# A change to a kernel

A Trainium2 kernel in raw Bass. Each change is traced through the code before it is run; then its result is given, and at the end why.

## The inputs

From the reference program:

~~~python
kernel_name = 'mk_seq_postln_d1_jaxref_r8_0e5d3e'
~~~

The reference program's inputs, by name, type and shape:

~~~text
L0_attn_x: float32 [4, 512, 128]
L0_attn_wq: float32 [128, 128]
L0_attn_wk: float32 [128, 128]
L0_attn_wv: float32 [128, 128]
L0_attn_wgq: float32 [128, 64]
L0_attn_wgk: float32 [128, 64]
L0_attn_wgv: float32 [128, 64]
L0_attn_r_out_w: float32 [64, 128]
L0_attn_gate_local_w: float32 [16, 8]
L0_attn_gate_remote_w: float32 [16, 8]
L0_attn_w_out: float32 [128, 128]
L0_ffn_W1: float32 [8, 128, 512]
L0_ffn_b1: float32 [8, 512]
L0_ffn_W2: float32 [8, 512, 128]
L0_ffn_b2: float32 [8, 128]
~~~

## The kernel

This version passes the check below. Parts that the changes do not touch are left out, as marked.

~~~python
from contextlib import ExitStack
import concourse.bass as bass
from concourse import mybir
ALU = mybir.AluOpType
ACT = mybir.ActivationFunctionType
AX = mybir.AxisListType
F32 = mybir.dt.float32
BF16 = mybir.dt.bfloat16
I32 = mybir.dt.int32
U32 = mybir.dt.uint32
P = 128
NEG = -1.0e30
# ... lines 13 to 15 left out
):
    NB, S, D = x.shape
    H, HD = gate_l.shape
    LD = wgq.shape[1]
    LH = LD // HD
    W = 32
# ... lines 22 to 25 left out
    VG = W * 2 + 2 * 16
    E, _, F = W1.shape
    FC = F // P
    KT_ = S // P
    T = NB * KT_
# ... lines 31 to 36 left out
    SEG = seg.shape[0] // E
    XW = D + 1
    EARLY = T - KT_
    FULL = (EARLY * P - E * (P - 1) + P - 1) // P
    HEAD = FULL - 1
    WR = 3
    TS = 40
    GT = P // TS
    TT = -(-E // GT)
    LAST = (T * P + E * (P - TS - 1)) // P
    NT2 = LAST - FULL
    ENTRIES = NT2 + 1
    SLOTS = LAST + 1
    ORDER = [1, 2, 3, 0, 4, 5, 6, 7]
    with ExitStack() as ctx:
        def sb(name, shape, dt=F32):
            return ctx.enter_context(nc.sbuf_tensor(name, shape, dt))
        def bank(name, dt=F32):
            return ctx.enter_context(nc.psum_tensor(name, [P, 512], dt))
        def sem(name):
            return ctx.enter_context(nc.semaphore(name))
# ... lines 58 to 63 left out
        ident = sb("ident", [P, P])
        warm = sb("warm", [1, 1])
        spare = sb("spare", [P, 512], BF16)
        half = sb("half", [P, 2])
# ... lines 68 to 107 left out
        before = sb("before", [P, P], BF16)
# ... lines 109 to 125 left out
        tail_table = sb("tail_table", [1, E], I32)
# ... lines 127 to 140 left out
        table = sb("table", [1, ENTRIES, 4], I32)
        bound_table = sb("bound_table", [1, 2], I32)
# ... lines 143 to 150 left out
        share = sb("share", [E, E, TS])
        fsum = sb("fsum", [P, FULL, D])
        w1f = sb("w1f", [P, WR, 2, F])
        w1a, w1b, w2a, w2b = (sb(n, [P, F]) for n in ("w1a", "w1b", "w2a", "w2b"))
        xs = sb("xs", [P, D])
        xsT = sb("xsT", [P, P])
        ha = sb("ha", [P, FC, P])
        hb = sb("hb", [P, FC, P])
        hc = sb("hc", [P, FC, P])
        xb = sb("xb", [P, D])
        ysum = sb("ysum", [P, D])
        y2 = sb("y2", [P, FULL, D])
# ... lines 163 to 167 left out
        xt = sb("xt", [P, TT, XW])
        xTt = sb("xTt", [P, E, TS])
        ysT = sb("ysT", [P, E, TS])
        y2t = sb("y2t", [P, TT, D])
        st2t = sb("st2t", [P, TT, 6])
        mv2t = sb("mv2t", [P, TT, 2])
        rstd2t = sb("rstd2t", [P, TT])
        yot = sb("yot", [P, TT, D])
        bS = [ctx.enter_context(nc.psum_tensor(f"bS{j}", [P, 1024], F32)) for j in range(2)]
        own = [bS[j][:].rearrange("p (z c) -> p z c", c=256)[:, 0:4:3, :] for j in range(2)]
        bT = bank("bT")
        bV = bank("bV")
# ... lines 180 to 188 stand in the diff
        wk_in, wq_in, wgq_in, wg_in, wv_in, wo_in, g_in = (
            sem(n) for n in ("wk_in", "wq_in", "wgq_in", "wg_in", "wv_in", "wo_in", "g_in"))
        gmat_ok = sem("gmat_ok")
# ... lines 192 to 228 left out
        placed = sem("placed")
        scattered = sem("scattered")
        scattered_late = sem("scattered_late")
        w1f_in = [sem(f"w1f_in{j}") for j in range(WR)]
        full_ok = sem("full_ok")
        jrow_ok = sem("jrow_ok")
        ranked = sem("ranked")
# ... lines 236 to 243 stand in the diff
        w1a_ok = sem("w1a_ok")
        w1b_ok = sem("w1b_ok")
        tail_in = [sem(f"tail_in{t}") for t in range(TT)]
        tail_up = sem("tail_up")
        tail_out = sem("tail_out")
# ... lines 249 to 255 left out
        tail_bn2 = sem("tail_bn2")
# ... lines 257 to 262 left out
        tails_ok = sem("tails_ok")
        table_ok = sem("table_ok")
# ... lines 265 to 272 left out
        xT_out = sem("xT_out")
        up_a = sem("up_a")
        up_b = sem("up_b")
# ... lines 276 to 280 left out
        y_ok = sem("y_ok")
        bn1 = sem("bn1")
        bn2 = sem("bn2")
        yo_ok = sem("yo_ok")
        out_in = sem("out_in")
        rs_eps = sem("rs_eps")
        rs_ok = sem("rs_ok")
# ... lines 288 to 293 left out
        def behind_remote(t):
            b, k = divmod(t, KT_)
            u = [("G", b + 1)] if k == 2 and b + 1 < NB else []
            if k == 1 and 2 <= b < NB:
                u.append(("R", b - 2))
            return u
        def behind_weighing(t):
            b, k = divmod(t, KT_)
            u = {0: [("K", b + 1)], 1: [("GQ", b + 1)]}.get(k, []) if b + 1 < NB else []
# ... lines 303 to 310 left out
        for use in (first_uses + early_uses + [("V", 0)] + others(0)
                    + [u for t in range(1, T + 3) for u in [("R", NB - 2)] * (t == T - 1) + [("V", t)] * (t < T) + others(t)]):
            pj[use] = len(pj)
        early_bank = {("WT", 0): bS[0][:, 0:512], ("WG", 0): bS[0][:, 512:1024], ("K", 0): bT, ("Q", 0): bS[1][:, 0:512], ("GQ", 0): bV, ("G", 0): bL}
        block = ctx.enter_context(nc.Block())
        def load_table(eng, tab, entries, ready, most, least=0):
            eng.wait_ge(ready, 1)
            return [eng.value_load(tab[0:1, i:i + 1], min_val=least, max_val=most) for i in entries]
        rows1, experts1 = table1[:, 0, :], table1[:, 1, :]
        def load_bound(eng):
            return load_table(eng, bound_table, [0], table_ok, LAST, FULL + 1)[0]
        def entry_of(k):
            return nc.s_assert_within(k - FULL, 0, NT2 - 1,
                                      skip_runtime_bounds_check_because="the loop ends at the table's last entry")
        def first_expert(eng, name):
# ... lines 326 to 335 stand in the diff
            return eng.tensor_tensor(
                dst, src.unsqueeze(1).to_broadcast([src.shape[0], n, src.shape[1]]),
                mask.unsqueeze(2).to_broadcast([src.shape[0], n, src.shape[1]]), ALU.mult)
        @block.sync
        def _(sp):
            xr = x.rearrange("b (k p) d -> b p k d", p=P)
            def load_x(b):
                sp.dma_start(x_tok[:, b * KT_:(b + 1) * KT_, :], xr[b]).then_inc(x_in[b], 16)
            load_x(0)
            for dst, src, s in ((wv_s[:], wv, wv_in), (wgq_s[:, 0:LD], wgq, wgq_in),
# ... lines 346 to 349 left out
                sp.dma_start(dst, src).then_inc(s, 16)
            load_x(1)
            sp.dma_start(b2q[:], b2).then_inc(b2q_in, 16)
            sp.dma_start(b1r[:], b1.rearrange("e (c p) -> (e c) p", p=P)).then_inc(b_in, 16)
            sp.wait_ge(pad_ok, 1)
            sp.dma_start(seg.rearrange("(e s) w -> s e w", e=E)[0:P, :, :],
                         padrows[:].unsqueeze(1).to_broadcast([P, E, XW])).then_inc(padded, 16)
            for t in range(T):
                sp.wait_ge(exped[1], t + 1)
                if t < NB - 2:
                    load_x(t + 2)
# ... lines 361 to 368 stand in the diff
            def load_full_weights(j):
                if j >= WR:
                    sp.wait_ge(up_b, j - WR + 1)
# ... lines 372 to 390 stand in the diff
            def load_tile(k, row):
                sp.wait_ge(kept, k * 16)
# ... lines 393 to 415 stand in the diff
        def _(pool):
            count = [0]
            def link(ins):
# ... lines 419 to 424 left out
            link(nc.gpsimd.memset(ident[:], 0.0))
            nc.gpsimd.affine_select(out=ident[:], in_=ident[:], compare_op=ALU.not_equal, fill=1.0, base=0,
# ... lines 427 to 436 left out
            nc.gpsimd.memset(half[:, 0:1], -0.5)
            nc.gpsimd.memset(half[:, 1:2], EPS)
# ... lines 439 to 477 left out
            def slot_shares():
                link(nc.gpsimd.memset(share[:], 0.0))
                for i, first in enumerate((0, 1, 1 - E)):
                    ins = nc.gpsimd.affine_select(out=share[:], in_=share[:], compare_op=ALU.not_equal, fill=1.0,
                                                  base=first, pattern=[[1, E], [0, TS]], channel_multiplier=-1)
                    if i < 2:
                        link(ins)
                    else:
                        ins.then_inc(share_ok, 1)
# ... lines 487 to 497 left out
            def expand_gk(b):
                pool.wait_ge(pj_free, pj[("G", b)] + 1)
                q = b % 2
                for m in (slice(0, 1), slice(1, KT_)):
                    n = m.stop - m.start
                    nc.gpsimd.tensor_tensor(
# ... lines 504 to 506 left out
                        blk16[0:LD, 0:LH].unsqueeze(1).unsqueeze(3).to_broadcast([LD, n, LH, LB]),
                        ALU.mult).then_inc(gk_done, 1)
                nc.gpsimd.tensor_tensor(
                    GVx[:, q, :, :, 0:2 * HD],
                    GVr[:].rearrange("p (m a c) -> p m a c", m=KT_, a=LP),
                    headmask[:].rearrange("p (a c) -> p a c", a=LP).unsqueeze(1).to_broadcast([P, KT_, LP, 2 * HD]),
                    ALU.mult).then_inc(gv_done, 1)
            def layernorm(t):
# ... lines 515 to 517 left out
                ins = nc.gpsimd.tensor_tensor(rstd[:, q, :], rstd[:, q, :], half[:, 0:1], ALU.pow)
# ... lines 519 to 524 left out
            def scatter(c, rows, done):
                pool.wait_ge(placed, c + 1)
                if c == 0:
                    pool.wait_ge(padded, 16)
                for t in rows:
                    pool.wait_ge(ln_done, t + 1)
                    nc.gpsimd.indirect_dma_start(seg, bass.IndirectOffsetOnAxis(ap=pos[:, t:t + 1], axis=0),
                                                 x1[:, t, :], None).then_inc(done, 16)
            latent_constants()
            gate_columns()
            negated_identity()
# ... lines 536 to 542 stand in the diff
                    scatter(2, chunks[2], scattered)
                if t >= 3:
                    layernorm(t - 3)
                if KT_ <= t + 3 < T:
                    expand_k(t + 3)
# ... lines 548 to 553 stand in the diff
                    nc.gpsimd.tensor_tensor(b2s[:, 0:E - 1, :], b2r[:, 0:E - 1, :], b2r[:, 1:E, :],
                                            ALU.add).then_inc(b2_ok, 1)
                    nc.gpsimd.tensor_tensor(b2s[:, E - 1, :], b2r[:, E - 1, :], b2r[:, 0, :], ALU.add).then_inc(b2_ok, 1)
                if 2 * KT_ + 1 <= t < 3 * KT_ + 1:
                    i = t - 2 * KT_ - 1
                    scatter(0, chunks[0][i:i + 1], scattered)
                elif 3 * KT_ + 1 <= t < T - 1:
                    i = 2 * (t - 3 * KT_ - 1)
                    scatter(1, chunks[1][i:i + 2], scattered)
            scatter(NB - 1, chunks[NB - 1], scattered_late)
            rows_out = out.rearrange("b s d -> (b s) d")
            def deviation(k):
                s = min(k, FULL - 1) if isinstance(k, int) else FULL - 1
                pool.wait_ge(bn2, k + 1)
                nc.gpsimd.tensor_tensor(rstd2[:, s:s + 1], mv2[:, s, 1:2], half[:, 1:2], ALU.add).then_inc(rs_eps, 1)
                pool.wait_ge(rs_eps, k + 1)
                nc.gpsimd.tensor_tensor(rstd2[:, s:s + 1], rstd2[:, s:s + 1], half[:, 0:1], ALU.pow).then_inc(rs_ok, 1)
            def store(k, at):
                pool.wait_ge(out_in, k * 16)
                nc.gpsimd.tensor_copy(idx[:], at.bitcast(U32)).then_inc(idx_ok, 1)
                pool.wait_ge(table_ok, 1)
                pool.wait_ge(idx_ok, k + 1)
                pool.wait_ge(yo_ok, k + 1)
                nc.gpsimd.indirect_dma_start(
                    rows_out, bass.IndirectOffsetOnAxis(ap=idx[:], axis=0), yo[:, FULL - 1, :], None,
                    bounds_check=T * P - 1, oob_is_err=False).then_inc(out_in, 16)
            pool.sem_inc(idx_ok, HEAD)
            deviation(0)
            for j in range(HEAD):
                if j + 1 < HEAD:
                    deviation(j + 1)
                pool.wait_ge(full_in[j], 16)
                pool.wait_ge(yo_ok, j + 1)
                nc.gpsimd.indirect_dma_start(
                    rows_out, bass.IndirectOffsetOnAxis(ap=xrow[:, j * XW + D:(j + 1) * XW].bitcast(U32), axis=0),
                    yo[:, j, :], None, bounds_check=T * P - 1, oob_is_err=False).then_inc(out_in, 16)
            deviation(HEAD)
            pool.wait_ge(full_in[HEAD], 16)
            store(HEAD, xrow[:, HEAD * XW + D:FULL * XW])
            last = load_bound(pool)
            with pool.Fori(FULL, last) as k:
                deviation(k)
                pool.wait_ge(kept, k * 16 + 16)
                store(k, xrow[:, bass.ds(k * XW + D, 1)])
            def tail_deviation(t):
                pool.wait_ge(tail_bn2, t + 1)
                n = len(groups_of(t)) * TS
                nc.gpsimd.tensor_tensor(rstd2t[0:n, t:t + 1], mv2t[0:n, t, 1:2], half[0:n, 1:2], ALU.add).then_inc(tail_eps, 1)
                pool.wait_ge(tail_eps, t + 1)
                nc.gpsimd.tensor_tensor(rstd2t[0:n, t:t + 1], rstd2t[0:n, t:t + 1], half[0:n, 0:1],
                                        ALU.pow).then_inc(tail_rs, 1)
            def tail_store(t):
                n = len(groups_of(t)) * TS
                pool.wait_ge(tail_in[t], 16 * len(groups_of(t)))
                pool.wait_ge(tail_yo, t + 1)
# ... lines 609 to 618 stand in the diff
            pool.wait_ge(table_ok, 1)
            pool.wait_ge(out_in, last * 16)
            pool.wait_ge(tail_stored, 16 * TT)
        @block.scalar
        def _(act):
            act.dma_start(wk_s[:], wk).then_inc(wk_in, 16)
            act.dma_start(wq_s[:], wq).then_inc(wq_in, 16)
            def take(use):
# ... lines 627 to 629 left out
                src = early_bank.get(use, bJ)
                if kind == "xT":
                    i = nc.scalar.copy(xT[:, q, W:], src[:])
                elif kind == "K":
                    i = nc.scalar.copy(KT[:, q, :], src[:])
                elif kind == "WT":
                    i = nc.scalar.copy(wqT[:], src[:, 0:P])
                elif kind == "WG":
                    i = nc.scalar.copy(wvg[:, :, 2 * W:VG], src[:, 0:2 * H].unsqueeze(1).to_broadcast([P, 2, 2 * H]))
                elif kind == "Q":
                    i = nc.scalar.copy(QT[:, q, :], src[:])
                elif kind == "GQ":
                    i = nc.scalar.copy(GQT[0:LD, q, :], src[0:LD, :])
                elif kind == "B":
                    i = nc.scalar.copy(b1c[:, 0:E * FC], bJ[:, 0:E * FC])
                elif kind == "R":
                    if n >= 1:
                        act.wait_ge(placed, n)
                    m = (len(chunks[n]) + 1) * E
                    i = nc.scalar.copy(ranks[:].rearrange("p k e -> p (k e)")[:, 0:m], bJ[:, 0:m])
                elif kind == "V":
                    if n >= 2:
                        act.wait_ge(pv_done, 3 * (n - 1))
                    for c in range(2):
                        h = slice(64 * c, 64 * c + 64)
                        e = 2 * W + (1 - c) * 2 * H
                        at = (1 - c) * VG
# ... lines 657 to 685 left out
            def turned_copy(t, j):
# ... lines 687 to 691 left out
                nc.scalar.copy(PTs[:, j, 0:m, :],
                               bT[:, 0:m * P].rearrange("p (c q) -> p c q", c=m)).then_inc(turned_out, 1)
            act.wait_ge(ident_ok, 1)
            nc.scalar.activation(warm[:], ident[0:1, 0:1], ACT.Exp)
# ... lines 696 to 698 left out
            def relus(dst, src, k, sem_up, bias_of, n, begin=0):
                act.wait_ge(sem_up, k + 1)
                for c in range(begin, n):
                    nc.scalar.activation(dst[:, c, :], src[:, c * P:(c + 1) * P], ACT.Relu,
                                         bias=bias_of(c)).then_inc(relu, 1)
            def columns_copy(k):
                act.wait_ge(xT_up, k + 1)
                nc.scalar.copy(xsT[:], bX[:, 0:P]).then_inc(xT_out, 1)
            for t in range(T + 3):
                if t >= 3:
                    act.wait_ge(attT_up, t - 2)
                    nc.scalar.copy(attT[:], aT).then_inc(attT_out, 1)
# ... lines 711 to 713 left out
                if t == T - 1:
                    take(("R", NB - 2))
                if t < T:
                    take(("V", t))
                if 2 <= t < T + 2:
                    act.wait_ge(remT_up, t - 1)
                    nc.scalar.copy(remT[:], rT).then_inc(remT_out, 1)
                if t == T + 1:
# ... lines 722 to 728 stand in the diff
                    exp(t, 0)
                for use in behind_latent(t):
                    take(use)
# ... lines 732 to 738 left out
            def bias_of(e):
                return lambda c: b1c[:, bass.ds(e * FC + c, 1)]
            def bias_at(e):
                return lambda c: b1c[:, e * FC + c:e * FC + c + 1]
            relus(ha, bA, 0, up_a, bias_of(experts[0]), FC)
            for j in range(FULL):
# ... lines 745 to 780 stand in the diff
                nc.scalar.copy(w1b[:], w1v[:, bass.ds(after * F + F, F)]).then_inc(w1b_ok, 1)
                act.wait_ge(half_down, k + 1)
                act.wait_ge(full_ok, 1)
                nc.scalar.copy(w2a[:], w2v[:, bass.ds(after * F, F)]).then_inc(w2a_ok, 1)
# ... lines 785 to 790 stand in the diff
                if i >= 3:
                    act.wait_ge(slot_down, i - 2)
                for c in range(FC):
                    nc.scalar.activation(h[:, c, 0:2 * TS], src[:, c * 2 * TS:(c + 1) * 2 * TS], ACT.Relu,
                                         bias=bias_at(e)(c)).then_inc(slot_relu, 1)
        @block.vector
        def _(dve):
# ... lines 798 to 816 left out
            for g in range(BLK):
                nc.vector.tensor_copy(ident4[g * W:(g + 1) * W, :],
                                      ident[g * W:(g + 1) * W, g * W:(g + 1) * W]).then_inc(rows_ok, 1)
# ... lines 820 to 822 left out
            def latent_masks(q):
                nc.vector.tensor_copy(GQT[LD:, q, :].rearrange("p (n c) -> p n c", c=CH),
                                      ident[LD:, LD:].unsqueeze(2).to_broadcast([LD, NL, CH])).then_inc(latent_ok, 1)
# ... lines 826 to 863 left out
            def normalise(t):
# ... lines 865 to 875 left out
                nc.vector.tensor_tensor(
                    rem[:, q, 0:LD].rearrange("p (a c d) -> p a c d", c=2, d=HD),
                    pv[:, HP:, 0:2 * HD].rearrange("p a (c d) -> p a c d", c=2),
                    rs[:, q, HP:, :].unsqueeze(3).to_broadcast([P, LP, 2, HD]), ALU.mult).then_inc(normed, 1)
# ... lines 880 to 925 left out
            def place(c):
# ... lines 927 to 939 left out
                nc.vector.tensor_copy(pos[:, chunks[c].start:chunks[c].stop], posf[:]).then_inc(placed, 1)
            def running(rows):
                src, dst, d = rows[0], rows[1], 1
                while d <= E:
                    link(nc.vector.tensor_tensor(dst[:, Z:], src[:, Z:], src[:, Z - d:Z + E + 1 - d], ALU.add))
                    src, dst, d = dst, (rows[2] if dst is rows[1] else rows[1]), 2 * d
# ... lines 946 to 961 left out
            def full_rows(upto):
                n = FULL
                ends = spread(upto[:, Z + 1:], n)
                row, expert = found1[:, 0, :], found1[:, 1, :]
# ... lines 966 to 971 left out
                nc.vector.tensor_copy(table1[:], found1[:]).then_inc(full_ok, 1)
            def count_tiles():
                link(nc.vector.tensor_scalar(tiles[:, 3, 0:E], nextrow[0:1, :], -float(TS), None, ALU.add))
                nc.vector.tensor_copy(tail_table[:], tiles[:, 3, 0:E]).then_inc(tails_ok, 1)
# ... lines 976 to 984 left out
                row, expert = found[:, :, 0], found[:, :, 1]
                nc.vector.tensor_scalar(bounds[:, 0:1], upto[:, Z + E:], float(FULL), None, ALU.add)
                nc.vector.tensor_scalar(bounds[:, 1:2], upto[:, Z + E:], float(HEAD), None, ALU.add)
# ... lines 988 to 997 left out
                link(nc.vector.tensor_reduce(row, cover[:], AX.X, ALU.add))
                nc.vector.tensor_copy(bound_table[:], bounds[:])
                link(nc.vector.tensor_copy(table[:], found[:]))
                dve.sem_inc(table_ok, 1)
# ... lines 1002 to 1007 left out
            for t in range(T + 3):
# ... lines 1009 to 1011 left out
                if t == T - 1:
                    mark(NB - 2)
# ... lines 1014 to 1028 stand in the diff
                        pooled(b + 1)
                    if t == T - 1:
                        place(NB - 2)
# ... lines 1032 to 1034 left out
                if k == 0 and 2 <= b < NB:
                    mark(b - 2)
                if k == 1 and 2 <= b < NB:
                    place(b - 2)
            q = (T - 1) % 2
            dve.wait_ge(rstd_ok, 1)
            nc.vector.tensor_scalar(x1[:, T - 1, 0:D], y[:, q, :], mv[:, q, 0:1], rstd[:, q, :],
                                    ALU.subtract, ALU.mult).then_inc(ln_done, 1)
# ... lines 1043 to 1049 stand in the diff
            def moments(k, s):
                dve.wait_ge(y_ok, k + 1)
                nc.vector.bn_stats(st2[:], y2[:, s, :]).then_inc(bn1, 1)
                dve.wait_ge(table_ok, 1)
                dve.wait_ge(bn1, k + 1)
                nc.vector.bn_aggr(mv2[:, s, :], st2[:]).then_inc(bn2, 1)
            def full_sum(j):
                dve.wait_ge(f_out, j + 1)
                nc.vector.tensor_tensor(ysum[:], fsum[:, j, :], b2f[:, bass.ds(experts[j] * D, D)],
                                        ALU.add).then_inc(biased, 1)
            def finish(s):
                nc.vector.tensor_scalar(yo[:, s, :], y2[:, s, :], mv2[:, s, 0:1], rstd2[:, s:s + 1],
                                        ALU.subtract, ALU.mult).then_inc(yo_ok, 1)
            def column_copy(k):
                dve.wait_ge(xT_up, k + 1)
                dve.wait_ge(up_b, k)
                nc.vector.tensor_copy(xsT[:], bX[:, 0:P]).then_inc(xT_out, 1)
            finished = 0
            for j in range(FULL):
# ... lines 1069 to 1074 left out
                for _ in range(j - 1 if j in (2, 3) else 0):
                    dve.wait_ge(rs_ok, finished + 1)
                    finish(finished)
                    finished += 1
            while finished < HEAD:
                dve.wait_ge(rs_ok, finished + 1)
                finish(finished)
# ... lines 1082 to 1111 stand in the diff
            finish(FULL - 1)
            def tail_flatten(t):
                n = len(groups_of(t))
                dve.wait_ge(slot_down, max(ORDER.index((g + s) % E) for g in groups_of(t) for s in range(2)) + 1)
                nc.vector.tensor_copy(ysT[:, t * GT:t * GT + n, :],
                                      slot_sum[t][:, 0:n * TS].rearrange("p (g r) -> p g r", g=n)).then_inc(tail_flat, 1)
            def tail_moments(t):
                n = len(groups_of(t)) * TS
                dve.wait_ge(tail_in[t], 16 * len(groups_of(t)))
                dve.wait_ge(tail_back, t + 1)
                nc.vector.scalar_tensor_tensor(y2t[0:n, t, :], slot_back[t][0:n, 0:D], 0.5, xt[0:n, t, 0:D], ALU.mult,
# ... lines 1123 to 1126 left out
                nc.vector.bn_aggr(mv2t[0:n, t, :], st2t[0:n, t, :]).then_inc(tail_bn2, 1)
            def tail_finish(t):
                n = len(groups_of(t)) * TS
                dve.wait_ge(tail_rs, t + 1)
                nc.vector.tensor_scalar(yot[0:n, t, :], y2t[0:n, t, :], mv2t[0:n, t, 0:1], rstd2t[0:n, t:t + 1],
                                        ALU.subtract, ALU.mult).then_inc(tail_yo, 1)
            tail_flatten(0)
# ... lines 1134 to 1141 stand in the diff
        @block.tensor
        def _(pe):
            mm = nc.tensor.matmul
            def half_heads(w, c):
                return w[:].rearrange("p (a c d) -> p a c d", c=2, d=HD)[:, :, c, :]
            def fill(use):
# ... lines 1148 to 1157 left out
                dst = early_bank.get(use, bJ)
                if kind == "xT":
                    pe.wait_ge(x_in[n], 16)
                    for i in range(KT_):
                        last = nc.tensor.transpose(bJ[:, i * P:(i + 1) * P], x_tok[:, n * KT_ + i, :], ident[:])
                elif kind == "WT":
                    pe.wait_ge(wq_in, 16)
                    last = nc.tensor.transpose(dst[:, 0:P], wq_s[:], ident[:])
# ... lines 1166 to 1203 left out
                else:
                    b, k = divmod(n, KT_)
                    for i in range(BLK):
                        o = k * P + i * W
                        for r in range(BLK):
                            w = o + (r % 2) * W
                            c = r // 2
                            at = (1 - c) * VG + i * (2 * W + (1 - c) * 2 * H)
# ... lines 1212 to 1289 left out
            def weigh(t, j):
# ... lines 1291 to 1302 left out
                else:
# ... lines 1304 to 1306 left out
                    for c in range(k + 1):
                        for i in range(BLK):
                            last = mm(bV[i * W:(i + 1) * W, HP * PW:(HP + LP) * PW], PTs[:, j, c, i * W:(i + 1) * W],
# ... lines 1310 to 1312 left out
            def keep_busy(n):
                for _ in range(n):
                    mm(bJ[:, 0:256], spare[:, 0:P], spare[:, 0:256], start=True, stop=True)
            def rank_last():
                n = NB - 1
                pe.wait_ge(marked, n + 1)
                pe.wait_ge(placed, n)
                oh = onehot[:].rearrange("p k e -> p (k e)")
                mm(bJ[:, 0:KT_ * E], before[:], oh, start=True, stop=False, skip_group_check=True)
                for i in range(1, KT_ + 1):
                    last = mm(bJ[:, i * E:(KT_ + 1) * E], ones[:], oh[:, 0:(KT_ + 1 - i) * E], start=False,
                              stop=(i == KT_), skip_group_check=True)
                last.then_inc(ranked, 1)
            def columns(k):
                if isinstance(k, int) and k < FULL:
                    pe.wait_ge(full_in[k], 16)
                    if k >= 1:
                        pe.wait_ge(xT_out, k)
                    nc.tensor.transpose(bX[:, 0:P], xrow[:, k * XW:k * XW + D], ident[:]).then_inc(xT_up, 1)
                else:
# ... lines 1333 to 1341 stand in the diff
            def up_full(j, s):
                if s == 0:
                    pe.wait_ge(w1f_in[j % WR], 32 * (j // WR + 1))
                up(lambda c: bB if s else bA, j, w1f[:, j % WR, s, :], up_b if s else up_a)
            def down_full(j, s):
                if s == 0 and j >= 1:
                    pe.wait_ge(f_out, j)
                h = hb if s else ha
                for c in range(FC):
                    pe.wait_ge(relu, (2 * j + s) * FC + c + 1)
                    last = mm(bY[:, 0:D], h[:, c, :], w2f[:, bass.ds((experts[j] + s) * F + c * P, P)],
                              start=(s == 0 and c == 0), stop=(s == 1 and c == FC - 1))
# ... lines 1354 to 1364 left out
            for t in range(T + 3):
                if 1 <= t <= T:
                    turn(t - 1, 0)
                if t == 0:
                    pe.wait_ge(wv_ok, 2)
                    pe.wait_ge(pj_free, pj[("WG", 0)] + 1)
# ... lines 1371 to 1381 stand in the diff
                    keep_busy(4)
# ... lines 1383 to 1388 stand in the diff
                if t == T - 1:
                    fill(("R", NB - 2))
                if 1 <= t < T:
# ... lines 1392 to 1398 left out
                if 2 <= t < T + 2:
# ... lines 1400 to 1402 left out
                    nc.tensor.transpose(rT, rem[:, t % 2, :], ident[:]).then_inc(remT_up, 1)
# ... lines 1404 to 1419 left out
                for use in behind_remote(t):
                    fill(use)
                if 1 <= t <= T:
# ... lines 1423 to 1432 stand in the diff
                if j + 1 < FULL:
                    columns(j + 1)
                down_full(j, 0)
                if j + 1 < FULL:
# ... lines 1437 to 1444 stand in the diff
                if j + 1 < FULL:
# ... lines 1446 to 1463 stand in the diff
                    pe.wait_ge(relu, by_act + c + 1)
# ... lines 1465 to 1470 stand in the diff
                    i = mm(bL[:, 0:D], hb[:, c, :], w2b[:, c * P:(c + 1) * P], start=False, stop=(c == FC - 1))
                i.then_inc(down, 1)
            HF = P // 2
            def slot_pass_up(i):
                e = ORDER[i]
# ... lines 1476 to 1481 stand in the diff
                    cols = xTt[:, e - 1:e + 1, :].rearrange("p g r -> p (g r)")
                for c in range(FC):
                    for h in range(2):
                        to = dst[h * HF:(h + 1) * HF, c * 2 * TS:(c + 1) * 2 * TS]
                        last_up = mm(to.rearrange("p (g r) -> p g r", g=2) if e == 0 else to,
                                     w1_s[:, e, c * P + h * HF:c * P + (h + 1) * HF], cols, start=True, stop=True)
                last_up.then_inc(slot_up, 1)
            def slot_pass_down(i):
# ... lines 1490 to 1492 left out
                parts = [(groups[0], 0), (groups[1], 1)] if e % GT == 0 else [(groups[0], 0)]
                for c in range(FC):
                    pe.wait_ge(slot_relu, FC * i + c + 1)
                    for g, q in parts:
                        n = TS if len(parts) == 2 else 2 * TS
                        at = (g % GT) * TS
                        for h in range(2):
                            last_down = mm(slot_sum[g // GT][h * HF:(h + 1) * HF, at:at + n],
                                           w2_s[:, e, c, h * HF:(h + 1) * HF], hid[:, c, q * TS:q * TS + n],
                                           start=False, stop=False, skip_group_check=True)
                last_down.then_inc(slot_down, 1)
            def slot_biases(t):
                gs = groups_of(t)
                mm(slot_sum[t][:, 0:len(gs) * TS], b2q[:],
                   share[:, gs.start:gs.stop, :].rearrange("p g r -> p (g r)"), start=True, stop=False,
                   skip_group_check=True)
            def turn_back(t):
                n = len(groups_of(t)) * TS
# ... lines 1511 to 1515 left out
                nc.tensor.transpose(slot_back[t][0:n, 0:D],
                                    ysT[:, t * GT:t * GT + len(groups_of(t)), :].rearrange("p g r -> p (g r)"),
                                    ident[:]).then_inc(tail_back, 1)
# ... lines 1519 to 1532 stand in the diff
                    turn_back(back)
                    back += 1
            while back < TT:
# ... lines 1536 to 1540 left out
def kernel(**inputs):
# ... lines 1542 to 1554 left out
    experts = inputs["L0_ffn_W1"].shape[0]
    args.append(nc.dram_tensor("groups", (experts * (n + P), P + 1), F32, kind="Internal").ap())
# ... lines 1557 to 1559 left out
~~~

## The check

Each version is built for the chip and then run in the instruction-level simulator with its race detector on. The run must end, and the outputs must be finite and agree with the reference within bounds. A version can fail by a data race, a semaphore race, a deadlock, NaN or inf, wrong values, a read of memory that it has not written, or a refusal by the build. The simulator fills memory that was never written with NaN and refuses most reads of bytes that still belong to an earlier tile.

## Change 1, to the kernel above

~~~diff
--- before.py
+++ after.py
@@ -180,9 +180,9 @@
         bJ = bank("bJ")
         bL = bank("bL")
         rT, rM, aT, wO = (bL[:, i * P:(i + 1) * P] for i in range(4))
-        bA, bB, bX, bY = bS[0][:, 0:512], bS[0][:, 512:1024], bS[1][:, 0:512], bV
+        bA, bB, bX, bY, bA2, bB2 = bS[0][:, 0:512], bS[0][:, 512:1024], bS[1][:, 0:512], bV, bJ, bT
         slot_sum = [bS[1][:, 512:1024], bV, bT]
-        slot_turn = [bJ, bT, bS[1][:, 512:1024]]
+        slot_turn = [bV, bT, bJ]
         slot_back = [bJ, bL, bJ]
         slot_hidden = [(ha, bA), (hb, bB), (hc, bX)]
         x_in = [sem(f"x_in{b}") for b in range(NB)]
@@ -236,8 +236,10 @@
         b1c_ok = sem("b1c_ok")
         share_ok = sem("share_ok")
         b2q_in = sem("b2q_in")
-        first_in = sem("first_in")
+        first_in = [sem(f"first_in{j}") for j in range(4)]
         half_down = sem("half_down")
+        up_a_half = sem("up_a_half")
+        up_b_half = sem("up_b_half")
         w2a_ok = sem("w2a_ok")
         w2b_ok = sem("w2b_ok")
         xb_ok = sem("xb_ok")
@@ -326,10 +328,18 @@
             kept_expert = eng.alloc_register(name)
             eng.reg_mov(kept_expert, load_table(eng, table[:, 0, :], [1], table_ok, E - 1)[0])
             return kept_expert
+        def load_row(eng, row, ready, most):
+            eng.wait_ge(ready, 1)
+            return list(nc.values_load_multi_w_load_instructions(
+                row, engines=[eng.engine], min_val=0, max_val=most,
+                skip_runtime_bounds_check_because="the table holds experts and rows of a group's own part only")[1])
         def load_next(eng, k):
             at = entry_of(k)
-            return eng.value_load(table[0:1, bass.ds(at, 1), 2:3].rearrange("a n c -> a (n c)"),
-                                  min_val=0, max_val=E - 1)
+            return load_row(eng, table[0:1, bass.ds(at, 1), 2:3].rearrange("a n c -> a (n c)"), table_ok, E - 1)[0]
+        def load_last1(eng):
+            return load_table(eng, bound_table, [1], table_ok, LAST - 1, FULL + 1)[0]
+        def load_all_experts(eng):
+            return load_row(eng, experts1, full_ok, E - 1)
         def groups_of(t):
             return range(t * GT, min((t + 1) * GT, E))
         def expand(eng, dst, src, mask, n):
@@ -361,8 +371,8 @@
                 if t == NB - 2:
                     sp.dma_start(b2r[:].rearrange("p e d -> p (e d)"),
                                  b2.rearrange("e d -> (e d)").partition_broadcast(P)).then_inc(b2_in, 16)
-                if t >= T - E - 4:
-                    e = t - (T - E - 4)
+                if t >= T - E - 5:
+                    e = t - (T - E - 5)
                     if e <= E:
                         sp.dma_start(w1_s[:, e, :], W1[e % E]).then_inc(f_in, 16)
                         sp.dma_start(w2_s[:, e, :, :], W2[e % E].rearrange("(c p) d -> p c d", p=P)).then_inc(f_in, 16)
@@ -372,19 +382,15 @@
                 for s in range(2):
                     sp.dma_start(w1f[:, j % WR, s, :].unsqueeze(1),
                                  W1[bass.ds((experts[j] + s) % E, 1)].rearrange("e p f -> p e f")).then_inc(w1f_in[j % WR], 16)
-            rows, experts = [], []
+            experts = load_all_experts(sp)
+            load_full_weights(0)
+            rows = load_row(sp, rows1, full_ok, E * SEG - P)
+            sp.wait_ge(scattered, 16 * EARLY)
             for j in range(FULL):
-                rows += load_table(sp, rows1, [j], full_ok, E * SEG - P)
-                if j == 0:
-                    experts += load_table(sp, experts1, [j], full_ok, E - 1)
-                    load_full_weights(j)
-                    sp.wait_ge(scattered, 16 * EARLY)
                 sp.dma_start(xrow[:, j * XW:(j + 1) * XW], seg[bass.ds(rows[j], P), :]).then_inc(full_in[j], 16)
                 if 1 <= j + 1 < WR:
-                    experts += load_table(sp, experts1, [j + 1], full_ok, E - 1)
                     load_full_weights(j + 1)
             for j in range(WR, FULL):
-                experts += load_table(sp, experts1, [j], full_ok, E - 1)
                 load_full_weights(j)
             sp.sem_inc(tile_in, 16 * FULL)
             sp.sem_inc(kept, 16 * FULL)
@@ -393,23 +399,30 @@
                 sp.wait_ge(xT_up, k)
                 sp.dma_start(xs[:], seg[bass.ds(row, P), 0:D]).then_inc(tile_in, 16)
                 sp.dma_start(xrow[:, bass.ds(k * XW, XW)], seg[bass.ds(row, P), :]).then_inc(kept, 16)
-            tail = load_table(sp, tail_table, range(E), tails_ok, E * SEG - TS)
+            e = load_row(sp, table[:, 0, 1:2], table_ok, E - 1)[0]
+            def first_w1(s, to):
+                sp.dma_start(to[:].unsqueeze(1),
+                             W1[bass.ds((e + s) % E, 1)].rearrange("e p f -> p e f")).then_inc(first_in[s], 16)
+            def first_w2(s, to):
+                sp.dma_start(to[:].rearrange("p (c d) -> p c d", c=FC),
+                             W2[bass.ds((e + s) % E, 1)].rearrange("e (c p) d -> p (e c) d", p=P)).then_inc(
+                                 first_in[2 + s], 16)
+            first_w1(0, w1a)
+            first_w1(1, w1b)
+            row = load_row(sp, table[:, 0, 0:1], table_ok, E * SEG - P)[0]
+            sp.wait_ge(scattered_late, 16 * KT_)
+            load_tile(FULL, row)
+            first_w2(0, w2a)
+            first_w2(1, w2b)
+            tail = load_row(sp, tail_table[:], tails_ok, E * SEG - TS)
             last = load_bound(sp)
-            e = load_table(sp, table[:, 0, :], [1], table_ok, E - 1)[0]
-            for s, w1_to, w2_to in ((0, w1a, w2a), (1, w1b, w2b)):
-                a = (e + s) % E
-                sp.dma_start(w1_to[:].unsqueeze(1),
-                             W1[bass.ds(a, 1)].rearrange("e p f -> p e f")).then_inc(first_in, 16)
-                sp.dma_start(w2_to[:].rearrange("p (c d) -> p c d", c=FC),
-                             W2[bass.ds(a, 1)].rearrange("e (c p) d -> p (e c) d", p=P)).then_inc(first_in, 16)
-            sp.wait_ge(scattered_late, 16 * KT_)
+            with sp.Fori(FULL + 1, last) as k:
+                at = entry_of(k)
+                load_tile(k, load_row(sp, table[0:1, bass.ds(at, 1), 0:1].rearrange("a n c -> a (n c)"),
+                                      table_ok, E * SEG - P)[0])
             for g in range(E):
                 h = (g % GT) * TS
                 sp.dma_start(xt[h:h + TS, g // GT, :], seg[bass.ds(tail[g], TS), :]).then_inc(tail_in[g // GT], 16)
-            with sp.Fori(FULL, last) as k:
-                at = entry_of(k)
-                load_tile(k, sp.value_load(table[0:1, bass.ds(at, 1), 0:1].rearrange("a n c -> a (n c)"),
-                                           min_val=0, max_val=E * SEG - P))
             sp.wait_ge(xT_up, last)
             sp.dma_start(xs[:], seg[(E - 1) * SEG:(E - 1) * SEG + P, 0:D]).then_inc(tile_in, 16)
         @block.gpsimd
@@ -536,7 +549,6 @@
             latent_counts()
             expand_gk(0)
             routing_constants()
-            slot_shares()
             for t in range(T + 3):
                 b, k = divmod(t, KT_)
                 if t == T:
@@ -548,6 +560,7 @@
                 if b + 1 < NB and k == 2:
                     expand_gk(b + 1)
                 if t == KT_:
+                    slot_shares()
                     pool.wait_ge(pj_free, pj[("B", 0)] + 1)
                     nc.gpsimd.tensor_copy(b1c[:, E * FC:], b1c[:, 0:FC]).then_inc(b1c_ok, 1)
                     pool.wait_ge(b2_in, 16)
@@ -609,10 +622,11 @@
                 nc.gpsimd.indirect_dma_start(
                     rows_out, bass.IndirectOffsetOnAxis(ap=xt[0:n, t, D:XW].bitcast(U32), axis=0), yot[0:n, t, :], None,
                     bounds_check=T * P - 1, oob_is_err=False).then_inc(tail_stored, 16)
+            pool.wait_ge(tail_bn2, 1)
+            pool.wait_ge(out_in, last * 16)
             tail_deviation(0)
-            pool.wait_ge(out_in, last * 16)
+            tail_store(0)
             tail_deviation(1)
-            tail_store(0)
             tail_deviation(2)
             tail_store(1)
             tail_store(2)
@@ -722,7 +736,9 @@
                     for s in (w1a_ok, w1b_ok, w2a_ok, w2b_ok):
                         act.sem_inc(s, FULL + 1)
                     act.sem_inc(half_down, FULL)
-                    experts = load_table(act, experts1, [0, 1], full_ok, E - 1)
+                    act.sem_inc(up_a_half, FULL)
+                    act.sem_inc(up_b_half, FULL)
+                    experts = load_all_experts(act)
                 if 1 <= t <= T:
                     turned_copy(t - 1, 2)
                 if t < T:
@@ -745,36 +761,31 @@
                 if j + 1 < FULL:
                     columns_copy(j + 1)
                     relus(hb, bB, j, up_b, bias_of(experts[j] + 1), FC)
-                    if j + 2 < FULL:
-                        experts += load_table(act, experts1, [j + 2], full_ok, E - 1)
                     relus(ha, bA, j + 1, up_a, bias_of(experts[j + 1]), FC)
                     act.wait_ge(down, j + 1)
                     nc.scalar.copy(fsum[:, j, :], bY[:, 0:D]).then_inc(f_out, 1)
             relus(hb, bB, HEAD, up_b, bias_of(experts[HEAD] + 1), FC // 2)
             columns_copy(FULL)
             relus(hb, bB, HEAD, up_b, bias_of(experts[HEAD] + 1), FC, FC // 2)
-            for t in range(TT):
-                n = len(groups_of(t))
-                act.wait_ge(tail_up, t + 1)
-                nc.scalar.copy(xTt[:, t * GT:t * GT + n, :],
-                               slot_turn[t][:, 0:n * TS].rearrange("p (g r) -> p g r", g=n)).then_inc(tail_out, 1)
             act.wait_ge(down, FULL)
             nc.scalar.copy(fsum[:, HEAD, :], bY[:, 0:D]).then_inc(f_out, 1)
             w1v = w1_s[:].rearrange("p e f -> p (e f)")
             w2v = w2_s[:].rearrange("p e c d -> p (e c d)")
-            last = load_bound(act)
             act.wait_ge(f_in, 32 * (E + 1))
+            last1 = load_last1(act)
             kept_expert = first_expert(act, "act_expert")
-            with act.Fori(FULL, last) as k:
-                e = act.snap(kept_expert, min_val=0, max_val=E - 1)
-                act.wait_ge(up_a, k + 1)
-                act.wait_ge(full_ok, 1)
+            def hidden(e, k):
                 for c in range(FC):
-                    nc.scalar.activation(ha[:, c, :], bA[:, c * P:(c + 1) * P], ACT.Relu,
+                    if c % 2 == 0:
+                        act.wait_ge(up_a if c else up_a_half, k + 1)
+                        act.wait_ge(full_ok, 1)
+                    src = bA2 if c >= FC // 2 else bA
+                    nc.scalar.activation(ha[:, c, :], src[:, c * P:(c + 1) * P], ACT.Relu,
                                          bias=bias_of(e)(c)).then_inc(relu, 1)
+            with act.Fori(FULL, last1) as k:
+                hidden(act.snap(kept_expert, min_val=0, max_val=E - 1), k)
                 after = load_next(act, k)
                 act.reg_mov(kept_expert, after)
-                act.wait_ge(full_ok, 1)
                 nc.scalar.copy(w1a[:], w1v[:, bass.ds(after * F, F)]).then_inc(w1a_ok, 1)
                 act.wait_ge(up_b, k + 1)
                 act.wait_ge(full_ok, 1)
@@ -785,6 +796,12 @@
                 act.wait_ge(down, k + 1)
                 act.wait_ge(full_ok, 1)
                 nc.scalar.copy(w2b[:], w2v[:, bass.ds(after * F + F, F)]).then_inc(w2b_ok, 1)
+            hidden(act.snap(kept_expert, min_val=0, max_val=E - 1), last1)
+            for t in range(TT):
+                n = len(groups_of(t))
+                act.wait_ge(tail_up, t + 1)
+                nc.scalar.copy(xTt[:, t * GT:t * GT + n, :],
+                               slot_turn[t][:, 0:n * TS].rearrange("p (g r) -> p g r", g=n)).then_inc(tail_out, 1)
             for i, e in enumerate(ORDER):
                 h, src = slot_hidden[i % 3]
                 act.wait_ge(slot_up, i + 1)
@@ -1014,15 +1031,13 @@
                 if t < T:
                     largest(t, 2)
                     largest(t, 0)
-                if t == T + 2:
-                    experts += load_table(dve, experts1, [2, 3], full_ok, E - 1)
                 if t >= 3:
                     residual(t - 3)
                 if t == T:
                     upto = full_tiles()
                     full_rows(upto)
                 if t == T + 1:
-                    experts = load_table(dve, experts1, [0, 1], full_ok, E - 1)
+                    experts = load_all_experts(dve)
                 if t < T:
                     largest(t, 1)
                     if k == 1 and b + 1 < NB:
@@ -1043,7 +1058,6 @@
             mark(NB - 1)
             place(NB - 1)
             take_tiles(upto)
-            experts += load_table(dve, experts1, [4], full_ok, E - 1)
             count_tiles()
             dve.wait_ge(b2_ok, 2)
             b2f = b2s[:].rearrange("p e d -> p (e d)")
@@ -1082,30 +1096,36 @@
                 finished += 1
             dve.sem_inc(relu_b, FULL * FC)
             dve.sem_inc(xb_ok, FULL)
-            last1 = load_table(dve, bound_table, [1], table_ok, LAST - 1, FULL)[0]
+            last1 = load_last1(dve)
             kept_expert = first_expert(dve, "dve_expert")
-            with dve.Fori(HEAD, last1) as last:
-                k = last + 1
+            def loop_tile(k, last, wait_store):
                 e = dve.snap(kept_expert, min_val=0, max_val=E - 1)
-                dve.wait_ge(up_b, k + 1)
                 dve.wait_ge(down, k)
                 for c in range(FC):
-                    nc.vector.tensor_scalar(hb[:, c, :], bB[:, c * P:(c + 1) * P],
+                    if c % 2 == 0:
+                        dve.wait_ge(up_b if c else up_b_half, k + 1)
+                    src = bB2 if c >= FC // 2 else bB
+                    nc.vector.tensor_scalar(hb[:, c, :], src[:, c * P:(c + 1) * P],
                                             b1c[:, bass.ds(e * FC + FC + c, 1)], 0.0, ALU.add, ALU.max).then_inc(relu_b, 1)
                 column_copy(k + 1)
-                dve.wait_ge(out_in, last * 16)
-                dve.wait_ge(rs_ok, k)
-                finish(FULL - 1)
                 dve.wait_ge(kept, k * 16 + 16)
                 dve.wait_ge(y_ok, k)
                 nc.vector.scalar_tensor_tensor(xb[:], b2f[:, bass.ds(e * D, D)], 0.5, xrow[:, bass.ds(k * XW, D)],
                                                ALU.mult, ALU.add).then_inc(xb_ok, 1)
                 dve.reg_mov(kept_expert, load_next(dve, k))
+                if wait_store:
+                    dve.wait_ge(out_in, last * 16)
+                dve.wait_ge(rs_ok, k)
+                finish(FULL - 1)
                 dve.wait_ge(down, k + 1)
                 dve.wait_ge(xb_ok, k + 1)
+                dve.wait_ge(yo_ok, k)
                 nc.vector.scalar_tensor_tensor(y2[:, FULL - 1, :], bL[:, 0:D], 0.5, xb[:], ALU.mult,
                                                ALU.add).then_inc(y_ok, 1)
                 moments(k, FULL - 1)
+            loop_tile(FULL, HEAD, False)
+            with dve.Fori(FULL, last1) as last:
+                loop_tile(last + 1, last, True)
             dve.wait_ge(table_ok, 1)
             dve.wait_ge(out_in, last1 * 16)
             dve.wait_ge(rs_ok, last1 + 1)
@@ -1134,8 +1154,8 @@
             tail_moments(0)
             tail_finish(0)
             tail_flatten(1)
+            tail_flatten(2)
             tail_moments(1)
-            tail_flatten(2)
             tail_moments(2)
             tail_finish(1)
             tail_finish(2)
@@ -1333,9 +1353,11 @@
                     pe.wait_ge(tile_in, k * 16 + 16)
                     pe.wait_ge(xT_out, k)
                     nc.tensor.transpose(bX[:, 0:P], xs[:], ident[:]).then_inc(xT_up, 1)
-            def up(bank_of, k, w, done):
+            def up(bank_of, k, w, done, half=None):
                 pe.wait_ge(xT_out, k + 1)
                 for c in range(FC):
+                    if c == FC // 2 and half is not None:
+                        last.then_inc(half, 1)
                     last = mm(bank_of(c)[:, c * P:(c + 1) * P], w[:, c * P:(c + 1) * P], xsT[:], start=True, stop=True)
                 last.then_inc(done, 1)
             w2f = w2_s[:].rearrange("p e c d -> p (e c d)")
@@ -1371,11 +1393,11 @@
                     fill(("V", 0))
                 if t < T:
                     score_latent(t)
+                if t == T + 2:
+                    experts = load_all_experts(pe)
                 if t >= 3:
                     pe.wait_ge(gated, t - 2)
                     nc.tensor.transpose(aT, att[:], ident[:]).then_inc(attT_up, 1)
-                if t == T + 2:
-                    columns(0)
                 if t < T:
                     score_rows(t)
                 if t >= T + 1:
@@ -1383,6 +1405,8 @@
                 if t >= 3:
                     pe.wait_ge(attT_out, t - 2)
                     mm(wO, attT[:], wout_s[:], start=True, stop=True).then_inc(proj_up, 1)
+                if t == T + 2:
+                    columns(0)
                 if 1 <= t <= T:
                     turn(t - 1, 1)
                     weigh(t - 1, 0)
@@ -1423,10 +1447,7 @@
                     weigh(t - 1, 2)
                 for use in behind_weighing(t):
                     fill(use)
-            def more_experts(js):
-                experts.extend(load_table(pe, experts1, js, full_ok, E - 1))
             pe.wait_ge(f_in, 32 * (E + 1))
-            experts = load_table(pe, experts1, [0, 1], full_ok, E - 1)
             up_full(0, 0)
             up_full(0, 1)
             for j in range(FULL):
@@ -1437,8 +1458,6 @@
                     up_full(j + 1, 0)
                 else:
                     columns(FULL)
-                if j + 2 < FULL:
-                    more_experts([j + 2])
                 down_full(j, 1)
                 if j == 0:
                     rank_last()
@@ -1446,18 +1465,17 @@
                     up_full(j + 1, 1)
                 if j == FULL - 2:
                     last = load_bound(pe)
-            for t in range(TT):
-                n = len(groups_of(t)) * TS
-                pe.wait_ge(tail_in[t], 16 * len(groups_of(t)))
-                nc.tensor.transpose(slot_turn[t][:, 0:n], xt[0:n, t, 0:D], ident[0:n, 0:n]).then_inc(tail_up, 1)
             pe.wait_ge(summed, T)
-            pe.wait_ge(first_in, 64)
+            pe.wait_ge(placed, NB)
+            pe.wait_ge(first_in[0], 16)
+            pe.wait_ge(first_in[1], 16)
             with pe.Fori(FULL, last) as k:
                 pe.wait_ge(w1a_ok, k + 1)
-                up(lambda c: bA, k, w1a, up_a)
+                up(lambda c: bA2 if c >= FC // 2 else bA, k, w1a, up_a, up_a_half)
                 pe.wait_ge(w1b_ok, k + 1)
-                up(lambda c: bB, k, w1b, up_b)
+                up(lambda c: bB2 if c >= FC // 2 else bB, k, w1b, up_b, up_b_half)
                 pe.wait_ge(y_ok, k)
+                pe.wait_ge(first_in[2], 16)
                 pe.wait_ge(w2a_ok, k + 1)
                 by_act = k * FC + FULL * FC
                 for c in range(FC):
@@ -1465,6 +1483,7 @@
                     i = mm(bL[:, 0:D], ha[:, c, :], w2a[:, c * P:(c + 1) * P], start=(c == 0), stop=False)
                 i.then_inc(half_down, 1)
                 columns(k + 1)
+                pe.wait_ge(first_in[3], 16)
                 pe.wait_ge(w2b_ok, k + 1)
                 for c in range(FC):
                     pe.wait_ge(relu_b, k * FC + c + 1)
@@ -1476,6 +1495,9 @@
                 dst = slot_hidden[i % 3][1]
                 if i >= 3:
                     pe.wait_ge(slot_relu, FC * (i - 2))
+                pe.wait_ge(tail_out, max(e, E - 1 if e == 0 else 0) // GT + 1)
+                if i == 2:
+                    pe.wait_ge(xT_out, last + 1)
                 if e == 0:
                     cols = xTt[:, 0:E:E - 1, :]
                 else:
@@ -1519,14 +1541,18 @@
             pe.wait_ge(b2q_in, 16)
             pe.wait_ge(share_ok, 1)
             pe.wait_ge(f_out, FULL)
-            pe.wait_ge(tail_out, TT)
             for t in range(TT):
-                slot_biases(t)
-            pe.wait_ge(xT_out, last + 1)
+                n = len(groups_of(t)) * TS
+                pe.wait_ge(tail_in[t], 16 * len(groups_of(t)))
+                nc.tensor.transpose(slot_turn[t][:, 0:n], xt[0:n, t, 0:D], ident[0:n, 0:n]).then_inc(tail_up, 1)
+            slot_biases(0)
             back = 0
             for i in range(E + 2):
                 if i < E:
                     slot_pass_up(i)
+                if i < TT - 1:
+                    pe.wait_ge(tail_out, i + 1)
+                    slot_biases(i + 1)
                 if i >= 2:
                     slot_pass_down(i - 2)
                 while back < TT and i - 3 >= max(ORDER.index((g + s) % E) for g in groups_of(back) for s in range(2)):
~~~

### Trace

1. The hunks, in order.
- Banks: `bA2 = bJ`, `bB2 = bT`; `slot_turn` becomes `[bV, bT, bJ]`.
- Semaphores: `first_in` splits in four; `up_a_half`, `up_b_half` are new.
- Helpers `load_row`, `load_last1` (least value `FULL + 1`), `load_all_experts`.
- SP: W1/W2 loads start one trip earlier; table rows load whole; tile FULL is peeled; the `xt` loads move behind the loop.
- Pool: `slot_shares` moves to `t == KT_`; the tail is reordered.
- ACT: `hidden` reads bA and bA2, last trip peeled; `xTt` copies move behind the loop.
- DVE: `loop_tile` reads bB and bB2, first trip peeled with no `out_in` wait; `finish` moves down; new `yo_ok` wait; `tail_flatten(2)` moves up.
- PE: `up` gets a half signal; `columns(0)` moves; new waits `placed`, `first_in[s]`, `tail_out`; tail transposes move behind the loop.

2. Sizes. `ORDER` gives E = 8. `GT = 128 // 40 = 3`, `TT = 3`. The loads `[0, 1]`, `[2, 3]`, `[4]` give FULL = 5, HEAD = 4. From FULL, `(EARLY*128 - 889) // 128 = 5` gives EARLY = 12; `range(KT_)` blocks filling bJ give KT_ = 4, T = 16. LAST = `(2048 + 8*87) // 128 = 21`. FC = 4 follows from 512-column banks, so halves are c = 0,1 and c = 2,3.

3. Weight loads. Before: t = 4..12 for e = 0..8. After: t = 3..11. Nine pairs give `f_in` = 288 = `32 * (E + 1)` both times. Count unchanged.

4. Bounds. `bounds` holds n + 5 and n + 4. `load_bound` already takes `FULL + 1` as least, so n >= 1. `load_last1` now declares `last1 >= 6`, that is n >= 2, where the old load declared 5. The lines that form n are left out. 2048 rows less 640 full rows and at most 320 tail rows leave at least 1088 rows, nine tiles or more, so both peels have a tile to work on.

5. Half signals. PE increments `up_a_half` on the c = 1 matmul, `up_a` on c = 3. ACT presets both half semaphores to 5; trip k = 5 waits 6, met only by PE. ACT reads bA while PE writes bJ, a different bank. At trip k+1 PE waits `w1a_ok >= k + 2`, from the copy after `hidden`; PE also waited `relu` for all four chunks in trip k. For bB and bT, PE waited `relu_b >= k*FC + 4` before the `down` matmul. Rewrites are ordered.

6. Is bJ free at k = 5? `rank_last` writes bJ and the reader increments `placed`; the new `pe.wait_ge(placed, NB)` closes that. bT was last read by `turned_copy` at t = T, earlier on ACT than the relus that PE waits for in `down_full`.

7. ACT peel. PE's loop needs `w1a_ok >= k + 1`: preset 6 serves k = 5, trips 5..last1-1 raise it to `last1 + 1`, which the last PE trip k = last1 needs. The peeled `hidden(..., last1)` supplies the last `relu` counts. Dropped with the last trip: waits on `up_b`, `half_down`, `down`. ACT then writes ha in slot pass 0 after `slot_up >= 1`, a matmul behind all loop matmuls; the Trainium skill, page "PSUM — Partial Sum Buffer", states that matmuls start and complete in program order. The w1a copy lost `act.wait_ge(full_ok, 1)`, but `hidden` waited `up_a >= k + 1`, so PE has finished reading w1a, itself after `first_in[0]`. w2a and w2b copies follow `half_down` and `down`, which follow `first_in[2]`, `first_in[3]`.

8. SP order. `load_tile(5)` waits `kept >= 80` (preset) and `xT_up >= 5`; loop k = 6 waits `kept >= 96`. Each `first_in[s]` has one DMA. The `xt` loads issue after tile last-1 and are awaited by `tail_in[t]`. The final `xs` load still waits `xT_up >= last`. No cycle: PE needs `tail_in` only after its loop.

9. DVE peel: does `finish(FULL - 1)` at k = 5 need `out_in >= 64`? It writes `yo[:, 4, :]` for the first time; stores 0..3 read `yo[:, j, :]` for j < 4. No earlier reader exists. At k = 6, `out_in >= 80` is the total of the five stores issued, and `store(5)` waits `yo_ok >= 6`, which comes later. The new `yo_ok >= k` orders `finish`'s read of `y2[:, 4]` before its rewrite; at k = 5 the count is 4 + 1 = 5. `xb` is rewritten after `y_ok >= k`.

10. Pool thresholds on `out_in`: stores 0..3 are in flight together, but `store(HEAD)` waits 64, their full sum. In the tail, `tail_store(0)` follows `out_in >= last * 16`; each deviation precedes its store. `share_ok` is awaited by PE far later.

11. Tail transposes. t = 0 writes bV = bY, last read by the `fsum` copy: `f_out >= FULL`. t = 1 writes bT, last read by DVE: `relu_b` awaited in the final trip. t = 2 writes bJ, last read by the peeled `hidden`: `relu` awaited likewise. `slot_biases(0)` writes `bS[1][:, 512:1024]`, the other bank from bX, which DVE may still read in `column_copy(last)`. `slot_biases(1)` into bV waits `tail_out >= 1`, `slot_biases(2)` into bT waits `tail_out >= 2`; each follows the copy out of that bank.

12. Slot passes. i = 0, e = 1 reads groups 0,1, waits 1. i = 2, e = 3 reads 2,3, waits 2, and writes bX after `xT_out >= last + 1`. i = 3, e = 0 reads 0,7, waits 3. e = 6 waits 3. All biases with `start=True` issue by i = 1, before the first down at i = 2, one per bank. `turn_back(0)` writes bJ at i >= 6, after `tail_out >= 3`.

13. Could ACT overwrite hb in slot pass 1 while DVE's last writes are pending? PE waited `relu_b` before `slot_up`, so the chain DVE, PE, ACT holds. `turn_back(1)` writes bL, read by DVE in its last trip; it needs `tail_flat`, and those waits are left out, but `tail_flatten(1)` follows that read's `y_ok` wait in `moments`.

14. DVE tail. `tail_flatten(2)` waits `slot_down >= 8`, before `tail_moments(1)`. PE reaches down 7 at i = 9; `turn_back(1)` (index 6) comes at i = 9 after it. If `turn_back(2)` waits for the bJ read in `tail_moments(0)`, that is earlier on DVE. No cycle.

15. Early table loads. PE loads experts at t = 18 on `full_ok`, raised by DVE at t = 16 after `residual(13)`, which needs earlier PE work only. `columns(0)` stays inside t = 18. Five experts and five rows, or eight tail rows, live in registers at once; the Trainium skill does not say how many registers a sequencer has.

16. Weighing. No printed line leaves an access unordered or a count unmet. The riskiest new access is the loop's write into bJ as `bA2`, closed by `pe.wait_ge(placed, NB)`; next is the unguarded first `finish`, which has no earlier reader. What remains open is the new multi-value load at build time and semaphore ordering in lines left out. The forecast is a pass.

Verdict before the run: it passes the check (chance of passing: 66 in 100).

### Result

The version passed the check. It also gave the right result on a Trainium2 chip.

## Why change 1 passed

A near version failed with a data race:

~~~text
RaceCondition: Single-core race (core 0)
WRITE(y2) without proper synchronization with prior op READ(y2) which is DVE instruction #400, but this WRITE is only synchronized with DVE instructions through #399.
Prior Instruction I-2864 : DVE TensorScalarPtr wait:S[rs_ok]>=5 out=[dt.float32@yo_set+512:[[640, 128], [1, 128]]] in=[dt.float32@y2_set+512:[[640, 128], [1, 128]], dt.float32@mv2_set+8:[[10, 128], [1, 1]], dt.float32@rstd2_set+4:[[5, 128], [1, 1]]] op0=AluOpType.subtract reverse0=False op1=AluOpType.mult reverse1=False apply_transpose=False is_tensor_scalar_addr=False is_scalar_tensor_tensor=False is_tensor_tensor_scan=False negate_second_output=False  update:S[yo_ok]++1
[cut]
~~~

From that version to this one:

~~~diff
--- before.py
+++ after.py
@@ -1120,4 +1120,5 @@
                 dve.wait_ge(down, k + 1)
                 dve.wait_ge(xb_ok, k + 1)
+                dve.wait_ge(yo_ok, k)
                 nc.vector.scalar_tensor_tensor(y2[:, FULL - 1, :], bL[:, 0:D], 0.5, xb[:], ALU.mult,
                                                ALU.add).then_inc(y_ok, 1)
~~~

The weakest place is `y2[:, FULL - 1, :]` in `loop_tile`. The change moves `finish(FULL - 1)`, which reads it, down past the `xb` instruction, so the next VectorE datapath instruction rewrites the same slice. Before the change the `xb` write stood between them, and `dve.wait_ge(xb_ok, k + 1)` was met only by that later instruction, which covered the read. After the move `xb_ok` is raised before `finish` and covers nothing of it.

The added `dve.wait_ge(yo_ok, k)` restores the order: four head finishes plus this one give 5 at k = 5, met only by the `finish` just issued.

The near version lacks that line. Its message names a WRITE(y2) synchronized through #399, one short of READ(y2) #400. The reader I-2864 waits `rs_ok >= 5`, reads `y2_set+512` (slot 4 of 128 columns) and updates `yo_ok`: the `finish` of the peeled trip k = 5. The writer is cut off in the message; the only printed write to that slice after this `finish` is the `scalar_tensor_tensor` into `y2`, and the added line stands directly before it.

The rule comes from the message: the race detector does not accept queue order between two VectorE datapath instructions as ordering a write after a read. The Trainium skill, page "VectorE: DVE Perf Modes", measures the same-engine hazard for read-after-write. The near version on a chip: not run.

The trace in hindsight. Step 9 decided it: it tied `yo_ok >= k` to the read of `y2[:, 4]` and counted 4 + 1 = 5. Step 16 ranked `bA2` and the first `finish` riskiest and missed this pair.

Step 13 holds: `slot_back = [bJ, bL, bJ]`, and the `y_ok` wait in `moments` does precede `tail_flatten(1)`; only the PE-side wait is unprinted.

Steps 4, 13 and 14 rested on left-out lines; steps 2 and 6 inferred FC, KT_ and the reader of bJ. The result settles the register doubt, the multi-value load and the bound on `last1` for these inputs.

To carry over. When a VectorE instruction is moved in raw Bass so that it reads a buffer just before the same engine rewrites it, check whether any wait before the write is still met by the reader or by a later instruction. A wait that covered the pair only through the old order no longer does.
